# Reordering the second-round gate and layer-norm work on the scalar and vector engines

A Trainium2 kernel in raw Bass, reviewed for correctness before it was run.

## The reference

~~~python
import numpy as np
import jax
import jax.numpy as jnp
def _softmax(x, axis=-1):
    return jax.nn.softmax(x, axis=axis)
def _gelu(x):
    return jax.nn.gelu(x, approximate=True)
def _silu(x):
    return jax.nn.silu(x)
def _sigmoid(x):
    return jax.nn.sigmoid(x)
def _layernorm(x, axis=-1, eps=1e-05):
    m = jnp.mean(x, axis=axis, keepdims=True)
    v = jnp.var(x, axis=axis, keepdims=True)
    return (x - m) / jnp.sqrt(v + eps)
def _scatter_add(tgt, idx, src, axis=0):
    return tgt.at[idx].add(src)
def _segment_sum(src, seg, n):
    return jax.ops.segment_sum(src, seg, n)
kernel_name = 'mk_gnn_resnorm_d1_gnn_r64_f66c49'
def setup_inputs(seed: int=0):
    np.random.seed(seed)
    _w = jnp.asarray
    def _rec_inputs():
        import jax
        import jax.numpy as jnp
        _gk = jax.random.key(seed)
        x = -0.000202 + 1 * jax.random.normal(jax.random.fold_in(_gk, 1), (100000, 128), jnp.float32)
        src = jax.random.randint(jax.random.fold_in(_gk, 2), (25000,), 0, 100000, jnp.int32)
        dst = jax.random.randint(jax.random.fold_in(_gk, 3), (25000,), 0, 100000, jnp.int32)
        _o = jnp.argsort(dst, stable=True)
        src = src[_o]
        dst = dst[_o]
        return (x, src, dst)
    x, src, dst = _rec_inputs()
    def _L0_gnn_setup():
        import jax, jax.numpy as jnp
        import numpy as np
        N_NODES = 50000
        N_EDGES = 12500
        H = 128
        T = 2
        key = jax.random.key(seed)
        ks = jax.random.split(key, 8)
        s = 0.05
        return {'h': jax.random.normal(ks[0], (N_NODES, H), jnp.float32), 'edges': jax.random.randint(ks[1], (N_EDGES, 2), 0, N_NODES, jnp.int64), 'W_msg': jax.random.normal(ks[2], (T, 2 * H, 2 * H), jnp.float32) * s, 'b_msg': jax.random.normal(ks[3], (T, 2 * H), jnp.float32) * s, 'W_ih': jax.random.normal(ks[4], (T, 3 * H, 2 * H), jnp.float32) * s, 'W_hh': jax.random.normal(ks[5], (T, 3 * H, H), jnp.float32) * s, 'b_ih': jax.random.normal(ks[6], (T, 3 * H), jnp.float32) * s, 'b_hh': jax.random.normal(ks[7], (T, 3 * H), jnp.float32) * s}
    _L0_gnn_all = _L0_gnn_setup()
    _L0_gnn_in = {k: v for k, v in _L0_gnn_all.items() if k in ('W_msg', 'b_msg', 'W_ih', 'W_hh', 'b_ih', 'b_hh')}
    del _L0_gnn_all
    return {'x': x, 'src': src, 'dst': dst, 'L0_gnn_W_msg': _L0_gnn_in['W_msg'], 'L0_gnn_b_msg': _L0_gnn_in['b_msg'], 'L0_gnn_W_ih': _L0_gnn_in['W_ih'], 'L0_gnn_W_hh': _L0_gnn_in['W_hh'], 'L0_gnn_b_ih': _L0_gnn_in['b_ih'], 'L0_gnn_b_hh': _L0_gnn_in['b_hh']}
def reference(x, src, dst, L0_gnn_W_msg, L0_gnn_b_msg, L0_gnn_W_ih, L0_gnn_W_hh, L0_gnn_b_ih, L0_gnn_b_hh):
    import jax
    import jax.numpy as jnp
    def _L0_gnn_ref(h, edges, W_msg, b_msg, W_ih, W_hh, b_ih, b_hh):
        import jax, jax.numpy as jnp
        import numpy as np
        N_NODES = 50000
        N_EDGES = 12500
        H = 128
        T = 2
        n_nodes, hd = h.shape
        src, dst = (edges[:, 0], edges[:, 1])
        deg = jax.ops.segment_sum(jnp.ones(edges.shape[0], h.dtype), dst, num_segments=n_nodes)
        has_msg = (deg > 0)[:, None]
        for t in range(W_msg.shape[0]):
            m_in = jnp.concatenate([h[src], h[dst]], axis=-1)
            m = m_in @ W_msg[t].T + b_msg[t]
            agg = jax.ops.segment_sum(m, dst, num_segments=n_nodes)
            gi = agg @ W_ih[t].T + b_ih[t]
            gh = h @ W_hh[t].T + b_hh[t]
            ir, iz, inn = (gi[:, :hd], gi[:, hd:2 * hd], gi[:, 2 * hd:])
            hr, hz, hn = (gh[:, :hd], gh[:, hd:2 * hd], gh[:, 2 * hd:])
            r = jax.nn.sigmoid(ir + hr)
            z = jax.nn.sigmoid(iz + hz)
            n = jnp.tanh(inn + r * hn)
            h_new = (1.0 - z) * n + z * h
            h = jnp.where(has_msg, h_new, h)
        return h
    edge_index_t = jnp.stack([src, dst], axis=1)
    x = _layernorm(x + _L0_gnn_ref(x, edge_index_t, L0_gnn_W_msg, L0_gnn_b_msg, L0_gnn_W_ih, L0_gnn_W_hh, L0_gnn_b_ih, L0_gnn_b_hh), axis=-1)
    return x
_drawn_inputs = setup_inputs
def setup_inputs(seed=0):
    import zlib
    import numpy as np
    out = dict(_drawn_inputs(seed))
    spreads = {}
    factors = {'L0_gnn_b_msg': 6.613, 'L0_gnn_b_ih': 5.745, 'L0_gnn_b_hh': 8.0}
    for name, (base, spread) in spreads.items():
        noise = np.random.default_rng([zlib.crc32(name.encode()), seed]).standard_normal(out[name].shape)
        drawn = base * np.exp(spread * noise) if base else spread * noise
        out[name] = jnp.asarray(drawn.astype(out[name].dtype))
    for name, factor in factors.items():
        out[name] = (out[name] * factor).astype(out[name].dtype)
    return out
~~~

## The kernel before

This version passed the check below.

Parts that the change does not touch are left out, as marked.

~~~python
from contextlib import ExitStack
import concourse.bass as bass
from concourse import mybir
P = 128
TILES = 4
SLOTS = P * TILES
RING = 4
WIDE = 8
LAG = 5
SCT_LAG = 2
LN_ROWS = 16
ACT_ROWS = 14
SKIP = float(1 << 20)
EPS = 1e-5
F32 = mybir.dt.float32
BF16 = mybir.dt.bfloat16
F32R = mybir.dt.float32r
I32 = mybir.dt.int32
ALU = mybir.AluOpType
ACT = mybir.ActivationFunctionType
def build(nc, x, src, dst, W_msg, b_msg, W_ih, W_hh, b_ih, b_hh, out):
    N, H = x.shape
    E = src.shape[0]
    assert H == P and W_msg.shape[0] == 2
    NB = -(-E // SLOTS)
    NT = NB * TILES
    EP = NB * SLOTS
    LAST = NB - 1
    BODIES1 = LAST // RING
    BODIES = LAST // WIDE
    assert NB == BODIES1 * RING + 1 == BODIES * WIDE + 1
    HALF = BODIES1 // 2
    FIRST_B = HALF * RING
    assert HALF >= 2 and BODIES1 - HALF >= 3 and SCT_LAG <= RING
    LN_FULL = N // (P * LN_ROWS)
    LN_TAIL_P = (N - LN_FULL * P * LN_ROWS) // LN_ROWS
    assert LN_TAIL_P * LN_ROWS + LN_FULL * P * LN_ROWS == N and 0 < LN_TAIL_P < P
    assert LN_FULL == 2 * (LAST - FIRST_B) == LAST
    CHUNKS = 2 * FIRST_B
    COPY = N // (CHUNKS * 16) * 16
    COPY_REST = N - COPY * CHUNKS
    assert 0 < COPY_REST < COPY and COPY_REST % 16 == 0
    LN_STEPS = 14
    assert LN_STEPS < LN_ROWS
    GUESS = float(0x5f3759df - (1 << 30) - (1 << 22))
    PAIRS_UP_TO = 2 * (LAST - 2 - FIRST_B) + 1
    assert PAIRS_UP_TO == LAST - 3
    GATES = 4 * P
    ctx = ExitStack()
    with ctx:
        def sb(name, shape, dt=F32):
            return ctx.enter_context(nc.sbuf_tensor(name, shape, dt))
        def sem(name):
            return ctx.enter_context(nc.semaphore(name))
        def sems(name, n):
            return [sem(f"{name}{k}") for k in range(n)]
        dst_s = nc.dram_tensor("dst_s", [EP + 2], I32, kind="Internal").ap()
        src_s = nc.dram_tensor("src_s", [EP], I32, kind="Internal").ap()
        h_table = nc.dram_tensor("h_table", [N, P], F32, kind="Internal").ap()
        xd_spill = nc.dram_tensor("xd_spill", [NB, P, SLOTS], F32, kind="Internal").ap()
        rows_d = nc.dram_tensor("rows_d", [3, EP], BF16, kind="Internal").ap()
        deg_d = nc.dram_tensor("deg_d", [1, EP], F32, kind="Internal").ap()
# ... lines 63 to 74 left out
        stage = [sb(f"stage{k}", [P, 2 * TILES], I32) for k in range(RING)]
        stage_out = [sb(f"stage_out{k}", [P, TILES], I32) for k in range(WIDE)]
        WA = [sb("WA0", [P, 3 * P]), sb("WA1", [P, 3 * P], F32R)]
        WA_lo = sb("WA_lo", [P, 3 * P], F32R)
        WD = [sb(f"WD{t}", [P, 3 * P]) for t in range(2)]
        WH = [sb("WH0", [P, 3 * P]), sb("WH1", [P, 3 * P], F32R)]
        WH_lo = sb("WH_lo", [P, 3 * P], F32R)
        WB = [sb(f"WB{t}", [96, GATES], BF16) for t in range(2)]
# ... lines 83 to 87 left out
        psS = [ctx.enter_context(nc.psum_tensor(f"psS{k}", [P, SLOTS], F32)) for k in range(2)]
        psD = [ctx.enter_context(nc.psum_tensor(f"psD{k}", [P, SLOTS], F32)) for k in range(2)]
        psG = [ctx.enter_context(nc.psum_tensor(f"psG{k}", [P, 2, GATES], F32)) for k in range(2)]
        with ExitStack() as first:
            def sb_1(name, shape):
                return first.enter_context(nc.sbuf_tensor(name, shape, F32))
# ... lines 94 to 102 left out
        xd = [sb(f"xd{k}", [P, TILES, P]) for k in range(RING)]
        y = [sb(f"y{k}", [P, TILES, P]) for k in range(WIDE)]
        hout = npre
        off = [0]
# ... lines 107 to 160 left out
        class Round:
            def __init__(self, p, wide):
# ... lines 163 to 177 left out
                self.updated = sem(f"updated_{p}")
        R1, R2 = Round("1", RING), Round("2", WIDE)
        ln_in = sems("ln_in", 4)
        ln_out = sems("ln_out", 4)
# ... lines 182 to 199 left out
        f_coef = sem("f_coef")
        f_done = sem("f_done")
        out_staged = sem("out_staged")
        final_out = sems("final_out", WIDE)
        block = ctx.enter_context(nc.Block())
        def known(b):
# ... lines 206 to 221 left out
        def round_2(eng, step):
            bodies(eng, step, WIDE, 0, BODIES)
            step(LAST, 0, BODIES)
        def uses(R, u, i):
# ... lines 226 to 347 left out
        def _(pool):
# ... lines 349 to 408 left out
            def scatter_2(b, u):
                wait_apart(pool, out_staged, b + 1)
                wait_apart(pool, f_done, b + 1)
                scatter(out, y[u][:, :, :].rearrange("p r f -> p (r f)"), stage_out[u], 0, final_out[u])
            for k in range(4):
                pool.wait_ge(ln_out[k], (LN_FULL // 4 + (k == 0)) * 16)
            def step_2(b, u, i):
                gather_2(b, u)
                if at_least(b, LAG):
                    scatter_2(b - LAG, (u - LAG) % WIDE)
            round_2(pool, step_2)
            for b in range(LAST - LAG + 1, LAST + 1):
                scatter_2(b, b % WIDE)
            for u in range(WIDE):
                pool.wait_ge(final_out[u], (BODIES + (u == 0)) * 16 * TILES)
        @block.tensor
        def _(pe):
# ... lines 426 to 476 left out
                    nc.tensor.transpose(psS[v][:, t * P:(t + 1) * P], srcbuf[k][:, t * P:(t + 1) * P], ident[:, :])
                for t in range(TILES):
                    last = nc.tensor.transpose(psD[v][:, t * P:(t + 1) * P], dstbuf[k][:, t * P:(t + 1) * P],
                                               ident[:, :])
                last.then_inc(R.turned, 1)
            def gates(R, w, b, u, i, groups=(0, 1)):
                v = u % 2
                pe.wait_ge(R.scanned, b + 1)
                pe.wait_ge(R.hT_ready, b + 1)
                if R is R2:
                    pe.wait_ge(a_hi_ready, b + 1)
                    pe.wait_ge(a_lo_ready, b + 1)
                pe.wait_ge(R.rows_in[u % RING], (uses(R, u, i) + 1) * (48 if R is R1 else 64))
                for g in groups:
                    q = 2 * b + g
                    if at_least(b, 1):
                        pe.wait_ge(R.npre_done, q - 1)
                    for t in range(2):
                        c = slice((2 * g + t) * P, (2 * g + t + 1) * P)
                        G = psG[g][:, t, :]
                        nc.tensor.matmul(G, degl[u % RING][:, c], WB[w][:, :], start=True, stop=False)
                        nc.tensor.matmul(G[:, 0:3 * P], dhT[v][:, c], WD[w][:, :], start=False, stop=False)
                        if R is R1:
                            nc.tensor.matmul(G[:, 0:3 * P], aT[v][:, c], WA[w][:, :], start=False, stop=False)
                            last = nc.tensor.matmul(G[:, P:4 * P], hT[v][:, c], WH[w][:, :], start=False, stop=True)
                        else:
                            h_hi = hT_hi[v]
                            nc.tensor.matmul(G[:, 0:3 * P], aT_hi[v][:, c], WA[w][:, :], start=False, stop=False)
                            nc.tensor.matmul(G[:, 0:3 * P], aT_hi[v][:, c], WA_lo[:, :], start=False, stop=False)
                            nc.tensor.matmul(G[:, 0:3 * P], aT_lo[v][:, c], WA[w][:, :], start=False, stop=False)
                            nc.tensor.matmul(G[:, P:4 * P], h_hi[:, c], WH[w][:, :], start=False, stop=False)
                            nc.tensor.matmul(G[:, P:4 * P], h_hi[:, c], WH_lo[:, :], start=False, stop=False)
                            last = nc.tensor.matmul(G[:, P:4 * P], hT_lo[v][:, c], WH[w][:, :], start=False, stop=True)
                    last.then_inc(R.gated, 1)
            def turn_next(R, b, u, i, dst_n):
                if not known(b) or b < LAST:
                    turn(R, b + 1, (u + 1) % R.wide, i + (u == R.wide - 1), dst_n)
            def step_a(b, u, i):
                turn_next(R1, b, u, i, 16 * TILES)
                gates(R1, 0, b, u, i)
            def step_b(b, u, i):
                gates(R1, 0, b, u, i, (0,))
                turn_next(R1, b, u, i, 16 * TILES)
                gates(R1, 0, b, u, i, (1,))
            turn(R1, 0, 0, 0, 16 * TILES)
            round_1(pe, step_a, step_b)
            def step_2(b, u, i):
                turn_next(R2, b, u, i, 1)
                gates(R2, 1, b, u, i)
            turn(R2, 0, 0, 0, 1)
            round_2(pe, step_2)
        @block.scalar
        def _(act):
            act.wait_ge(w_t, 1)
            for t in range(2):
                nc.scalar.activation(wihT[t][:, 0, :], psS[t][:, 0:3 * P], ACT.Copy)
                nc.scalar.activation(wihT[t][:, 1, :], psD[t][:, 0:3 * P], ACT.Copy)
                last = nc.scalar.activation(WH[t][:, :], psG[t][:, 0, 0:3 * P], ACT.Copy)
            last.then_inc(w_tc, 1)
            def evac(R, b, u):
                act.wait_ge(R.turned, b + 1)
                if at_least(b, 2):
                    act.wait_ge(R.gated, 2 * (b - 1))
                to = (hT if R is R1 else hT_hi)[u % 2]
                nc.scalar.activation(to[:, :], psD[u % 2][:, :], ACT.Copy).then_inc(R.hT_ready, 1)
            def a_high(b, u):
                act.wait_ge(R2.scan_a, b + 1)
                nc.scalar.activation(aT_hi[u % 2][:, :], aT[u % 2][:, :], ACT.Copy).then_inc(a_hi_ready, 1)
            def sigmoids(R, b, g):
                q = 2 * b + g
                act.wait_ge(R.gated, q + 1)
                if at_least(b, 1):
                    act.wait_ge(R.updated, q - 1)
                nc.scalar.activation(rz[g][:, :, :], psG[g][:, :, P:3 * P], ACT.Sigmoid).then_inc(R.rz_ready, 1)
            def tanhs(R, b, g):
                act.wait_ge(R.npre_done, 2 * b + g + 1)
                nc.scalar.activation(nn[g][:, :, :], npre[g][:, :, :], ACT.Tanh).then_inc(R.tanh_done, 1)
            def ln_apply(s, k, rows):
                act.wait_ge(ln_coef, s + 1)
                n, v = ln_p(s), k % 2
                for r in rows:
                    last = nc.scalar.activation(lnbuf[k][0:n, r, :], lnbuf[k][0:n, r, :], ACT.Identity,
                                                bias=small[v][0:n, 7, r:r + 1], scale=small[v][0:n, 6, r:r + 1])
                last.then_inc(ln_done, 1)
            def stage_h1(q, k, before):
                act.wait_ge(R1.updated, 2 * q + 2)
                if at_least(q, 4):
                    act.wait_ge(scattered[k], before * 16 * TILES)
                nc.scalar.activation(sctbuf[k][:, :], h1[:, cols(q)], ACT.Copy).then_inc(h1_staged, 1)
            def step_a(b, u, i):
                if at_least(b, 1):
                    tanhs(R1, b - 1, 1)
                evac(R1, b + 1, u + 1)
                sigmoids(R1, b, 0)
                tanhs(R1, b, 0)
                sigmoids(R1, b, 1)
            def step_b(b, u, i):
                for g in range(2):
                    q, k, before = stream(b, u, i, g)
                    if g == 0:
                        tanhs(R1, b - 1, 1)
                    else:
                        tanhs(R1, b, 0)
                        if not known(b) or b < LAST:
                            evac(R1, b + 1, u + 1)
                    if not known(q) or q <= PAIRS_UP_TO:
                        stage_h1(q, k, before)
                    elif g == 1:
                        stage_h1(b - 1, (b - 1) % 4, (b - 1) // 4)
                    sigmoids(R1, b, g)
                    if at_least(q, 1) and (not known(q) or q < LN_FULL):
                        ln_apply(q - 1, (k - 1) % 4, range(ACT_ROWS))
            evac(R1, 0, 0)
            round_1(act, step_a, step_b)
            tanhs(R1, LAST, 1)
            stage_h1(LAST, 0, LAST // 4)
            def load_h(b, u):
                if at_least(b, RING):
                    act.wait_ge(R2.updated, 2 * (b - RING) + 2)
                nc.scalar.activation(dstbuf[u % RING][:, :], h1[:, cols(b)], ACT.Copy)\
                  .then_inc(R2.dst_in[u % RING], 1)
            def f_sqrt(b, v):
                act.wait_ge(f_w, b + 1)
                nc.scalar.activation(small[v][:, 4, 0:TILES], small[v][:, 3, 0:TILES], ACT.Sqrt,
                                     bias=eps_col[:, :], scale=0.25).then_inc(f_sd, 1)
            def f_apply(b, u, tiles):
                act.wait_ge(f_coef, b + 1)
                v = u % 2
                for t in tiles:
                    last = nc.scalar.activation(y[u][:, t, :], y[u][:, t, :], ACT.Identity,
                                                bias=small[v][:, 7, t:t + 1], scale=small[v][:, 5, t:t + 1])
                if tiles[-1] == TILES - 1:
                    last.then_inc(f_done, 1)
            for u in range(RING):
                act.wait_ge(spilled[u], (BODIES1 + (u == 0)) * 16)
            for u in range(RING):
                load_h(u, u)
            for s in (LN_FULL - 1, LN_FULL):
                ln_apply(s, s % 4, range(ACT_ROWS))
            act.wait_ge(R1.gated, 2 * NB)
            evac(R2, 0, 0)
            for k in range(4):
                act.wait_ge(scattered[k], (LAST // 4 + (k == 0)) * 16 * TILES)
            a_high(0, 0)
            def step_2(b, u, i):
                if not known(b) or b < LAST:
                    evac(R2, b + 1, u + 1)
                if at_least(b, 1):
                    tanhs(R2, b - 1, 1)
                sigmoids(R2, b, 0)
                if not known(b) or b < LAST:
                    a_high(b + 1, u + 1)
                if at_least(b, 2):
                    f_sqrt(b - 2, (u - 2) % 2)
                tanhs(R2, b, 0)
                if at_least(b, 2):
                    f_apply(b - 2, (u - 2) % WIDE, (0, 1))
                sigmoids(R2, b, 1)
                if not known(b) or b + RING - 1 <= LAST and b >= 1:
                    load_h(b + RING - 1, u + RING - 1)
                if at_least(b, 2):
                    f_apply(b - 2, (u - 2) % WIDE, (2, 3))
            round_2(act, step_2)
            tanhs(R2, LAST, 1)
            for b in (LAST - 1, LAST):
                f_sqrt(b, b % 2)
                f_apply(b, b % WIDE, range(TILES))
        @block.vector
        def _(dve):
            links = [0]
            def link(ins):
                links[0] += 1
                ins.then_inc(prep_v, 1)
                dve.wait_ge(prep_v, links[0])
            for k in range(RING):
                nc.vector.memset(degl[k][0:64, :], 0.0)
                nc.vector.memset(degl[k][64:96, :], 1.0)
            last = nc.vector.memset(ones_f, 1.0)
            for k in range(2):
                nc.vector.memset(aT[k][:, SLOTS - 1:SLOTS], 0.0)
                nc.vector.memset(dhT[k][:, SLOTS - 1:SLOTS], 0.0)
            nc.vector.memset(carry[0:1, 0:1], 0.0)
            for k in range(4):
                nc.vector.memset(f_idx[k], 0.0)
            nc.vector.memset(f_same, 0.0)
            link(nc.vector.memset(f_out, 0.0))
            dve.wait_ge(idx_in, 8 * 16)
            for k in range(4):
                nc.vector.tensor_copy(f_idx[k][:, 0:P], raw_idx[k][:, 0:P])
                last = nc.vector.tensor_copy(f_idx[k][0:NT - P, P:2 * P], raw_idx[k][0:NT - P, P:2 * P])
            link(last)
            link(nc.vector.tensor_tensor(f_same, f_idx[0], f_idx[1], ALU.is_equal))
            nc.vector.tensor_tensor(f_prev, f_idx[0], f_idx[3], ALU.is_equal)
            for c in range(2):
                h = slice(c * P, (c + 1) * P)
                nc.vector.tensor_scalar(f_head[:, h], f_idx[0][:, h], f_idx[3][:, c * P:c * P + 1], None,
                                        ALU.is_equal)
            link(nc.vector.tensor_scalar(f_node, f_idx[0], 0.0, None, ALU.max))
            nc.vector.scalar_tensor_tensor(out=f_out, in0=f_same, scalar=SKIP, in1=f_node,
                                           op0=ALU.mult, op1=ALU.add).then_inc(idx_f, 1)
            dve.wait_ge(idx_t, 1)
            for k in range(3):
                last = nc.vector.tensor_copy(
                    idx_all[:, :, k, :], psG[k % 2][:, k // 2, 0:NT].rearrange("p (b t) -> p b t", t=TILES))
            link(last)
            def stage_idx(b, u, ready, scat=False):
                d, a = (stage_out, slice(2, 3)) if scat else (stage, slice(0, 2))
                nc.vector.tensor_copy(d[u][:, :].rearrange("p (b k t) -> p b k t", b=1, t=TILES),
                                      idx_all[:, bass.ds(b, 1), a, :]).then_inc(ready, 1)
            for u in range(RING):
                stage_idx(u, u, staged)
            for c in range(2):
                h = slice(c * P, (c + 1) * P)
                last = nc.vector.tensor_tensor_scan(f_local[:, h], f_prev[:, h], ones_f[:, h], 0.0,
                                                    ALU.mult, ALU.add)
            last.then_inc(ends_ready, 1)
            dve.wait_ge(consts, 3)
            link(nc.vector.tensor_tensor(sel[:, :], ident[:, 0:3], ident[:, 32:35], ALU.add))
            nc.vector.tensor_tensor(sel[:, :], sel[:, :], ident[:, 64:67], ALU.add).then_inc(idx_ready, 1)
            dve.wait_ge(ends_row, 1)
            link(nc.vector.tensor_copy(ends[0:1, :], psS[0][0:1, :]))
            nc.vector.tensor_tensor_scan(carry[0:1, 1:2 * P + 1], ends[0:1, 2 * P:4 * P], ends[0:1, 0:2 * P], 0.0,
                                         ALU.mult, ALU.add).then_inc(carry_row, 1)
            dve.wait_ge(carry_in, 1)
            link(nc.vector.tensor_copy(carry_col, psD[0][:, 0:2]))
            for c in range(2):
                h = slice(c * P, (c + 1) * P)
                last = nc.vector.scalar_tensor_tensor(out=f_deg[:, h], in0=f_head[:, h], scalar=carry_col[:, c:c + 1],
                                                      in1=f_local[:, h], op0=ALU.mult, op1=ALU.add)
            link(last)
            nc.vector.tensor_copy(b_same, f_prev)
            link(nc.vector.tensor_copy(b_hi, f_deg))
            nc.vector.tensor_tensor(b_lo, f_deg, b_hi, ALU.subtract).then_inc(deg_ready, 1)
            dve.wait_ge(w_in, 2 * 7 * 16)
            for t in range(2):
                for c in range(2):
                    last = nc.vector.tensor_copy(bm_rep[t][:, c, :], bm_col[t][:, c:c + 1].broadcast_to([P, 96]))
            last.then_inc(bm_ready, 1)
            dve.wait_ge(w_tc, 1)
            dve.wait_ge(idx_ready, 1)
            dve.wait_ge(w_c, 1)
            for t in range(2):
                nc.vector.tensor_copy(WA[t][:, :], psS[t][:, 0:3 * P])
                if t == 1:
                    nc.vector.tensor_tensor(WH_lo[:, :], psG[t][:, 0, 0:3 * P], WH[t][:, :].bitcast(F32), ALU.subtract)
                nc.vector.tensor_copy(WD[t][:, :], psD[t][:, 0:3 * P])
                B, bi, bh = bias_f[t], bih_rep[t], bhh_rep[t]
                nc.vector.tensor_copy(B[0:64, 0:3 * P], psG[t][0:64, 1, 0:3 * P])
                nc.vector.memset(B[0:64, 3 * P:4 * P], 0.0)
                nc.vector.tensor_copy(B[64:96, 0:P], bi[64:96, 2 * P:3 * P])
                nc.vector.tensor_tensor(B[64:96, P:3 * P], bi[64:96, 0:2 * P], bh[64:96, 0:2 * P], ALU.add)
                link(nc.vector.tensor_copy(B[64:96, 3 * P:4 * P], bh[64:96, 2 * P:3 * P]))
                if t == 1:
                    nc.vector.tensor_tensor(WA_lo[:, :], psS[t][:, 0:3 * P], WA[t][:, :].bitcast(F32), ALU.subtract)
                rem = B
                for k in range(3):
                    link(nc.vector.tensor_copy(part[t][k][0:96, :], rem[0:96, :]))
                    if k < 2:
                        link(nc.vector.tensor_tensor(rest[t][k][0:96, :], rem[0:96, :], part[t][k][0:96, :],
                                                     ALU.subtract))
                        rem = rest[t][k]
                link(nc.vector.tensor_scalar(pick[t][0][0:96, :], part[t][0][0:96, :], sel[0:96, 0:1], None, ALU.mult))
                link(nc.vector.scalar_tensor_tensor(out=pick[t][1][0:96, :], in0=part[t][1][0:96, :],
                                                    scalar=sel[0:96, 1:2], in1=pick[t][0][0:96, :],
                                                    op0=ALU.mult, op1=ALU.add))
                last = nc.vector.scalar_tensor_tensor(out=WB[t][:, :], in0=part[t][2][0:96, :],
                                                      scalar=sel[0:96, 2:3], in1=pick[t][1][0:96, :],
                                                      op0=ALU.mult, op1=ALU.add)
            last.then_inc(w_ready, 1)
            def scan_src(R, b, u, i):
                v = u % 2
                dve.wait_ge(R.rows_in[u % RING], (uses(R, u, i) + 1) * (48 if R is R1 else 64))
                dve.wait_ge(R.turned, b + 1)
                if at_least(b, 2):
                    dve.wait_ge(R.gated, 2 * (b - 1))
                if at_least(b, 1):
                    dve.wait_ge(R.scan_a, b)
                nc.vector.tensor_tensor_scan(aT[v][:, :], same[u % RING][:, :], psS[v][:, :],
                                             aT[1 - v][:, SLOTS - 1:SLOTS], ALU.mult, ALU.add).then_inc(R.scan_a, 1)
            def scan_dst(R, b, u):
                v = u % 2
                dve.wait_ge(R.hT_ready, b + 1)
                if R is R1:
                    if at_least(b, 1):
                        dve.wait_ge(R.scanned, b)
                    nc.vector.tensor_tensor_scan(dhT[v][:, :], same[u % RING][:, :], psD[v][:, :],
                                                 dhT[1 - v][:, SLOTS - 1:SLOTS], ALU.mult, ALU.add)\
                      .then_inc(R.scanned, 1)
                else:
                    nc.vector.tensor_tensor(dhT[v][:, :], deg_rep[u % RING][:, :], psD[v][:, :], ALU.mult)\
                      .then_inc(R.scanned, 1)
            def h_low(b, u):
# ... lines 769 to 772 left out
            def a_low(b, u):
                v = u % 2
                dve.wait_ge(a_hi_ready, b + 1)
                nc.vector.tensor_tensor(aT_lo[v][:, :], aT[v][:, :], aT_hi[v][:, :].bitcast(F32), ALU.subtract)\
                  .then_inc(a_lo_ready, 1)
            def gate_hn(R, b, g):
                dve.wait_ge(R.rz_ready, 2 * b + g + 1)
                nc.vector.tensor_tensor(npre[g][:, :, :], rz[g][:, :, 0:P], psG[g][:, :, 3 * P:4 * P],
                                        ALU.mult).then_inc(R.rh_done, 1)
            def add_inn(R, b, g):
                dve.wait_ge(R.rh_done, 2 * b + g + 1)
                nc.vector.tensor_tensor(npre[g][:, :, :], npre[g][:, :, :], psG[g][:, :, 0:P],
                                        ALU.add).then_inc(R.npre_done, 1)
            def candidate(R, b, g):
                gate_hn(R, b, g)
                add_inn(R, b, g)
            def h_minus_n(R, b, u, g):
                h = dstbuf[u % RING][:, g * 2 * P:(g + 1) * 2 * P].rearrange("p (t f) -> p t f", t=2)
                dve.wait_ge(R.tanh_done, 2 * b + g + 1)
# ... lines 792 to 799 left out
            def update(R, b, u, g, to, between=None):
                h_minus_n(R, b, u, g)
                if between:
                    between()
# ... lines 804 to 863 left out
                if at_least(q, 4):
                    dve.wait_ge(scattered[k], before * 16 * TILES)
                stage_idx(q, k, sct_staged, scat=True)
            def step_a(b, u, i):
                next_indices(b, u, i)
                scan_src(R1, b + 1, (u + 1) % RING, i + (u == RING - 1))
                if at_least(b, 1):
                    update(R1, b - 1, u - 1, 1, h1_group(b - 1, 1))
                candidate(R1, b, 0)
                scan_dst(R1, b + 1, u + 1)
                update(R1, b, u, 0, h1_group(b, 0))
                candidate(R1, b, 1)
            def step_b(b, u, i):
                more = not known(b) or b < LAST
                if not known(b) or b + RING <= LAST:
                    next_indices(b, u, i)
                for g in range(2):
                    q, k, before = stream(b, u, i, g)
                    if not known(q) or q <= PAIRS_UP_TO:
                        sct_indices(q, k, before)
                    elif g == 1:
                        sct_indices(b - 1, (b - 1) % 4, (b - 1) // 4)
                    streams = not known(q) or q < LN_FULL
                    if streams:
                        ln_stats(q, k, before, range(LN_STEPS))
                    if more and g == 1:
                        scan_src(R1, b + 1, (u + 1) % RING, i + (u == RING - 1))
                        scan_dst(R1, b + 1, u + 1)
                    tail = (lambda: ln_stats(q, k, before, range(LN_STEPS, LN_ROWS))) if streams else None
                    if g == 0:
                        update(R1, b - 1, u - 1, 1, h1_group(b - 1, 1), tail)
                    else:
                        update(R1, b, u, 0, h1_group(b, 0), tail)
                    candidate(R1, b, g)
                    if streams and at_least(q, 1):
                        ln_apply(q - 1, (k - 1) % 4)
            dve.wait_ge(w_ready, 1)
            scan_src(R1, 0, 0, 0)
            scan_dst(R1, 0, 0)
            round_1(dve, step_a, step_b)
            update(R1, LAST, 0, 1, h1_group(LAST, 1))
            sct_indices(LAST, 0, LAST // 4)
            for u in range(RING):
                stage_idx(u, u, staged2)
            ln_stats(LN_FULL, 0, LN_FULL // 4, range(LN_ROWS))
            ln_apply(LN_FULL - 1, (LN_FULL - 1) % 4)
            for c in range(LN_STEPS):
                ln_chain_step(LN_FULL, 0, c)
            ln_apply(LN_FULL, 0)
            dve.wait_ge(R1.scanned, NB)
            for k in range(2):
                last = nc.vector.memset(aT[k][:, SLOTS - 1:SLOTS], 0.0)
            link(last)
            for u in range(RING):
                dve.wait_ge(scattered[u], (LAST // 4 + (u == 0)) * 16 * TILES)
            dve.wait_ge(ln_done, LN_FULL + 1)
            for k in range(4):
                dve.wait_ge(ln_out[k], (LN_FULL // 4 + (k == 0)) * 16)
            def residual(b, u, i, g):
                k = u % RING
                if g == 0:
                    dve.wait_ge(xd_in[k], uses(R2, u, i) * 16 + 16)
                    if not known(i) or i > 0:
                        dve.wait_ge(final_out[u], i * 16 * TILES)
                dve.wait_ge(R2.updated, 2 * b + g + 1)
                nc.vector.tensor_tensor(y[u][:, 2 * g:2 * g + 2, :], hout[g][:, :, :], xd[k][:, 2 * g:2 * g + 2, :],
                                        ALU.add)\
                  .then_inc(y_done, 1)
            def y_stats(b, u, g):
                dve.wait_ge(y_done, 2 * b + g + 1)
                for t in (2 * g, 2 * g + 1):
                    last = nc.vector.bn_stats(st[u % 2][:, t, :], y[u][:, t, :])
                if g == 1:
                    last.then_inc(f_bn, 1)
            def moments_1(b, v):
                S, T = small[v][:, :, 0:TILES], st[v][:, 0:TILES, :]
                dve.wait_ge(f_bn, b + 1)
                if at_least(b, 2):
                    dve.wait_ge(f_done, b - 1)
                nc.vector.tensor_tensor(S[:, 0, :], T[:, :, 1], T[:, :, 4], ALU.add)
                nc.vector.tensor_tensor(S[:, 1, :], T[:, :, 1], T[:, :, 4], ALU.subtract)
                nc.vector.tensor_tensor(S[:, 2, :], T[:, :, 2], T[:, :, 5], ALU.add).then_inc(f_sum, 1)
            def moments_2(b, v):
                S = small[v][:, :, 0:TILES]
                dve.wait_ge(f_sum, 2 * b + 1)
                nc.vector.tensor_tensor(S[:, 1, :], S[:, 1, :], S[:, 1, :], ALU.mult).then_inc(f_sum, 1)
            def moments_3(b, v):
                S = small[v][:, :, 0:TILES]
                dve.wait_ge(f_sum, 2 * b + 2)
                nc.vector.scalar_tensor_tensor(out=S[:, 3, :], in0=S[:, 2, :], scalar=4.0 / P, in1=S[:, 1, :],
                                               op0=ALU.mult, op1=ALU.add).then_inc(f_w, 1)
            def finish_1(b, v):
                dve.wait_ge(f_sd, b + 1)
                nc.vector.reciprocal(small[v][:, 5, 0:TILES], small[v][:, 4, 0:TILES]).then_inc(f_rs, 1)
            def finish_2(b, v):
                S = small[v][:, :, 0:TILES]
                dve.wait_ge(f_rs, b + 1)
                nc.vector.scalar_tensor_tensor(out=S[:, 7, :], in0=S[:, 0, :], scalar=-0.5, in1=S[:, 5, :],
                                               op0=ALU.mult, op1=ALU.mult).then_inc(f_coef, 1)
            def step_2(b, u, i):
                more = not known(b) or b < LAST
                prev = at_least(b, 1)
                pu, pi = (u - 1) % WIDE, i - (u == 0)
                if not known(b) or b + RING <= LAST:
                    dve.wait_ge(R2.src_in[u % RING], (uses(R2, u, i) + 1) * 16 * TILES)
                    stage_idx(b + RING, u % RING, staged2)
                if not known(i) or i > 0:
                    dve.wait_ge(final_out[u], i * 16 * TILES)
                stage_idx(b, u, out_staged, scat=True)
                if more:
                    scan_src(R2, b + 1, u + 1 if u + 1 < WIDE else 0, i + (u + 1 == WIDE))
                if prev:
                    h_minus_n(R2, b - 1, pu, 1)
                gate_hn(R2, b, 0)
                if more:
                    h_low(b + 1, u + 1)
                add_inn(R2, b, 0)
                if more:
                    scan_dst(R2, b + 1, u + 1)
                if prev:
                    times_z(R2, b - 1, 1)
                if more:
                    a_low(b + 1, u + 1)
                if prev:
                    plus_n(R2, b - 1, 1, hout[1][:, :, :])
                if at_least(b, 2):
                    finish_1(b - 2, u % 2)
                if prev:
                    residual(b - 1, pu, pi, 1)
                if at_least(b, 2):
                    finish_2(b - 2, u % 2)
                h_minus_n(R2, b, u, 0)
                if prev:
                    y_stats(b - 1, pu, 1)
                times_z(R2, b, 0)
                if prev:
                    moments_1(b - 1, pu % 2)
                plus_n(R2, b, 0, hout[0][:, :, :])
                if prev:
                    moments_2(b - 1, pu % 2)
                gate_hn(R2, b, 1)
                residual(b, u, i, 0)
                add_inn(R2, b, 1)
                if prev:
                    moments_3(b - 1, pu % 2)
                y_stats(b, u, 0)
            scan_src(R2, 0, 0, 0)
            h_low(0, 0)
            scan_dst(R2, 0, 0)
            a_low(0, 0)
            round_2(dve, step_2)
            update(R2, LAST, 0, 1, hout[1][:, :, :])
            residual(LAST, 0, BODIES, 1)
            y_stats(LAST, 0, 1)
            moments_1(LAST, 0)
            moments_2(LAST, 0)
            moments_3(LAST, 0)
            for b in (LAST - 1, LAST):
                finish_1(b, b % 2)
                finish_2(b, b % 2)
_INS = ["x", "src", "dst", "L0_gnn_W_msg", "L0_gnn_b_msg", "L0_gnn_W_ih", "L0_gnn_W_hh", "L0_gnn_b_ih", "L0_gnn_b_hh"]
def kernel(**inputs):
    import numpy as np
    import concourse.bacc as bacc
    from concourse import mybir as mb
    from concourse.bass_utils import run_bass_kernel_spmd as run
    nc = bacc.Bacc("TRN2", target_bir_lowering=False, num_devices=1)
    arrays, args = {}, []
    for name in _INS:
        a = np.ascontiguousarray(inputs[name])
        arrays[f"in_{name}"] = a
        args.append(nc.dram_tensor(f"in_{name}", a.shape, mb.dt.from_np(a.dtype), kind="ExternalInput").ap())
    out = nc.dram_tensor("out_rows", arrays["in_x"].shape, mb.dt.float32, kind="ExternalOutput").ap()
    build(nc, *args, out)
    r = run(nc, [arrays], core_ids=[0])
    return r.results[0]["out_rows"]
~~~

## The change

The change shortens the critical path of each second-round step. On the scalar engine, the second sigmoid group now runs before the first tanh, and the final normalisation runs as one four-tile block at the end of the step. On the vector engine, the second group's reset-gate product and add move up between the finishing operations of earlier blocks, so PSUM is released to the tensor engine sooner and semaphore latency is hidden behind independent work.

~~~diff
--- before.py
+++ after.py
@@ -598,16 +598,15 @@
             def f_sqrt(b, v):
                 act.wait_ge(f_w, b + 1)
                 nc.scalar.activation(small[v][:, 4, 0:TILES], small[v][:, 3, 0:TILES], ACT.Sqrt,
                                      bias=eps_col[:, :], scale=0.25).then_inc(f_sd, 1)
-            def f_apply(b, u, tiles):
+            def f_apply(b, u):
                 act.wait_ge(f_coef, b + 1)
                 v = u % 2
-                for t in tiles:
+                for t in range(TILES):
                     last = nc.scalar.activation(y[u][:, t, :], y[u][:, t, :], ACT.Identity,
                                                 bias=small[v][:, 7, t:t + 1], scale=small[v][:, 5, t:t + 1])
-                if tiles[-1] == TILES - 1:
-                    last.then_inc(f_done, 1)
+                last.then_inc(f_done, 1)
             for u in range(RING):
                 act.wait_ge(spilled[u], (BODIES1 + (u == 0)) * 16)
             for u in range(RING):
                 load_h(u, u)
@@ -627,21 +626,19 @@
                 if not known(b) or b < LAST:
                     a_high(b + 1, u + 1)
                 if at_least(b, 2):
                     f_sqrt(b - 2, (u - 2) % 2)
+                sigmoids(R2, b, 1)
                 tanhs(R2, b, 0)
-                if at_least(b, 2):
-                    f_apply(b - 2, (u - 2) % WIDE, (0, 1))
-                sigmoids(R2, b, 1)
                 if not known(b) or b + RING - 1 <= LAST and b >= 1:
                     load_h(b + RING - 1, u + RING - 1)
                 if at_least(b, 2):
-                    f_apply(b - 2, (u - 2) % WIDE, (2, 3))
+                    f_apply(b - 2, (u - 2) % WIDE)
             round_2(act, step_2)
             tanhs(R2, LAST, 1)
             for b in (LAST - 1, LAST):
                 f_sqrt(b, b % 2)
-                f_apply(b, b % WIDE, range(TILES))
+                f_apply(b, b % WIDE)
         @block.vector
         def _(dve):
             links = [0]
             def link(ins):
@@ -985,28 +982,28 @@
                 if more:
                     a_low(b + 1, u + 1)
                 if prev:
                     plus_n(R2, b - 1, 1, hout[1][:, :, :])
-                if at_least(b, 2):
-                    finish_1(b - 2, u % 2)
                 if prev:
                     residual(b - 1, pu, pi, 1)
                 if at_least(b, 2):
+                    finish_1(b - 2, u % 2)
+                gate_hn(R2, b, 1)
+                if at_least(b, 2):
                     finish_2(b - 2, u % 2)
-                h_minus_n(R2, b, u, 0)
                 if prev:
                     y_stats(b - 1, pu, 1)
+                h_minus_n(R2, b, u, 0)
+                add_inn(R2, b, 1)
+                if prev:
+                    moments_1(b - 1, pu % 2)
                 times_z(R2, b, 0)
                 if prev:
-                    moments_1(b - 1, pu % 2)
+                    moments_2(b - 1, pu % 2)
                 plus_n(R2, b, 0, hout[0][:, :, :])
                 if prev:
-                    moments_2(b - 1, pu % 2)
-                gate_hn(R2, b, 1)
+                    moments_3(b - 1, pu % 2)
                 residual(b, u, i, 0)
-                add_inn(R2, b, 1)
-                if prev:
-                    moments_3(b - 1, pu % 2)
                 y_stats(b, u, 0)
             scan_src(R2, 0, 0, 0)
             h_low(0, 0)
             scan_dst(R2, 0, 0)
~~~

## The check

The check is the build for the chip, then a run in the instruction-level simulator with its race detector on. The run must end, and the outputs must be finite and agree with the reference within bounds. The ways it can end:

A. it passes
B. a data race: two accesses to the same memory (SBUF, PSUM or DRAM) that nothing orders, a PSUM bank conflict among them
C. a semaphore race: a wait that different increments can meet, or an increment or clear that is not ordered with a wait and can change what the wait sees
D. deadlock or hang: instructions wait on each other for ever, whether the build finds the cycle, the simulator stops, or the run times out
E. NaN or inf turns up in an output or on the way
F. wrong values: finite, but they differ from the reference by more than the check allows
G. a read of memory that was never written or still holds another tile's data, or an access out of bounds
H. the build refuses the kernel: no space, an operand or instruction that the hardware rules do not allow, or a check of the builder such as low-precision accumulation
I. the chip stops the program with an error

## The review, before the run

With E = 25000 and SLOTS = 512, NB = 49, LAST = 48 and BODIES = 6. Only round 2 on ACT and DVE changes.

**Deadlock, checked.**
- In step b, `sigmoids(R2, b, 1)` needs `gated` 2b+2 and `updated` 2b. The second comes from `plus_n(R2, b - 1, 1, ...)`.
- DVE reaches that `plus_n` waiting on ACT directly only for `tanh_done` 2b, `rz_ready` 2b+1, `hT_ready` b+2 and `a_hi_ready` b+2. ACT issues all of these earlier in the step.
- `gate_hn(R2, b, 1)` then gets `rz_ready` 2b+2, `finish_1(b-2)` gets `f_sd` b-1, and `h_minus_n(b, 0)` gets `tanh_done` 2b+1.
- `f_apply(b-2)` comes last on ACT and needs `f_coef` b-1, which DVE reaches without needing that `f_apply`. There is no cycle.

**Counts, checked.**
- `tanh_done`, `rz_ready`, `npre_done`, `updated` and `y_done` are still raised in (b,0), (b,1) order.
- `f_done` still rises once per block, after tile 3.
- The epilogue handles blocks 47 and 48. `moments_1(48)` waits for `f_done` 47, which `f_apply(46)` in step 48 supplies.

**PSUM, checked.** `psG[1]` is read by the sigmoid, then by `gate_hn` (`rz_ready`), then by `add_inn` (`rh_done`). PE rewrites it only after `npre_done`. Releasing it earlier exposes no remaining reader.

**rz and nn, checked.**
- `sigmoids(b, 1)` overwrites `rz[1]` after `updated` 2b, so z of block b-1 has been used.
- At b = 0 that wait is skipped. The earlier `stage_h1(LAST, ...)` on ACT already waited for `R1.updated` 98, which covers the last round-1 reader.
- `tanhs(b, 1)` waits for `add_inn(b, 1)`, which follows the wait on `plus_n(b-1, 1)`.

**small, st and y, checked.**
- Slot v is rewritten by `moments_1(b-1)` only after `f_done` b-2.
- The `f_bn`, `f_sum` and `f_rs` waits still cover each read after write.
- `y[u]` is guarded by `final_out[u]`.

**npre[1], the place that deserves the least trust.** `hout = npre` makes `hout[1]` and `npre[1]` the same bytes.
- `residual(b - 1, pu, pi, 1)` reads `hout[1]`, and `gate_hn(R2, b, 1)` writes `npre[1]`.
- Before the change, `y_stats(b - 1, pu, 1)` stood between them. Its `dve.wait_ge(y_done, 2 * b + g + 1)`, with b-1 and g = 1, waits for `y_done` 2b, which is that residual's own increment. The residual had therefore finished before `gate_hn` started.
- Now the order is residual, `finish_1`, `gate_hn`, `finish_2`, `y_stats`, so the `y_done` wait comes after the overwrite.
- `finish_1` waits for `f_sd`, which comes from a square root for block b-2. `gate_hn` waits for `rz_ready` 2b+2. Its sigmoid waited for `updated` 2b, an event before the residual rather than after it. Neither proves the residual complete.
- At b = 1 `finish_1` is absent, so residual(0,1) and gate_hn(1,1) are adjacent.
- Only program order on DVE remains. The Trainium skill's VectorE page shows that consecutive Vector instructions are not a visibility fence for read after write. Here the pair is a write after a read, which a streaming engine would probably survive, so values should stay right.
- A detector that asks for a semaphore chain from the completion of the read would report it. In the visible DVE code the old version kept reuses like this one behind a wait on a later DVE increment. For group 0, `y_stats(b, u, 0)` still separates residual(b,0) from gate_hn(b+1,0).

**Numerics and build.** No formula, shape or dtype changes, and no new buffer is allocated. NaN, wrong values and refusal at build are unlikely.

The outcome turns on whether same-engine program order counts as ordering for a write after a read. The lost wait makes a race report slightly more likely than a pass.

Chances: A 40%, B 52%, C 2%, D 2%, E 0.5%, F 2%, G 0.5%, H 0.5%, I 0.5%.

Forecast: B

## The result

The version failed with a data race.

~~~text
RaceCondition: Single-core race (core 0)
WRITE(npre1) without proper synchronization with prior op READ(npre1) which is DVE instruction #2573, but this WRITE is only synchronized with DVE instructions through #2572.
Prior Instruction I-9985 : DVE TensorTensor wait:S[updated_2]>=2 out=[dt.float32@y0_set+256:[[512, 128], [1, 256]]] in=[dt.float32@npre1_set:[[256, 128], [1, 256]], dt.float32@xd0_set+256:[[512, 128], [1, 256]]] op=AluOpType.add  update:S[y_done]++1
Current Instruction I-9987 : DVE TensorTensor wait:S[rz_ready_2]>=4 out=[dt.float32@npre1_set:[[256, 128], [1, 256]]] in=[dt.float32@rz1_set:[[512, 128], [256, 2], [1, 128]], dt.float32@psG1_set+384:[[1024, 128], [512, 2], [1, 128]]] op=AluOpType.mult  update:S[rh_done_2]++1
~~~

## The repair

A later version passed the same check. Against the failing version:

~~~diff
--- before.py
+++ after.py
@@ -981,23 +981,23 @@
                     times_z(R2, b - 1, 1)
                 if more:
                     a_low(b + 1, u + 1)
                 if prev:
                     plus_n(R2, b - 1, 1, hout[1][:, :, :])
                 if prev:
                     residual(b - 1, pu, pi, 1)
                 if at_least(b, 2):
                     finish_1(b - 2, u % 2)
+                if prev:
+                    y_stats(b - 1, pu, 1)
                 gate_hn(R2, b, 1)
                 if at_least(b, 2):
                     finish_2(b - 2, u % 2)
-                if prev:
-                    y_stats(b - 1, pu, 1)
                 h_minus_n(R2, b, u, 0)
                 add_inn(R2, b, 1)
                 if prev:
                     moments_1(b - 1, pu % 2)
                 times_z(R2, b, 0)
                 if prev:
                     moments_2(b - 1, pu % 2)
                 plus_n(R2, b, 0, hout[0][:, :, :])
                 if prev:
~~~

## Which parts matter

Each of these was run through the same check:

- only the part of the repair at lines 990 to 990 (from `gate_hn(R2, b, 1)`) of the failing version: failed with a data race ("RaceCondition: Single-core race (core 0) / WRITE(st0) without proper synchronization with prior op WRITE(st0) which is DVE instruction #2574, but this WRITE is only synchronized with DVE instructions through #2573. / Prior Instruction I-9987 : DVE BNStats wait:S[y_done]>=2 out=[dt.float32@st0_set+12:[[96, 128], [1, 6]]] in=[dt.float32@y0_set+256:[[512, 128], [1, 128]]] ")
- only the part of the repair at lines 993 to 994 (from `if prev:`) of the failing version: failed with a data race, as before

## Why

**The shared bytes.** `hout = npre` makes `hout[1]` and `npre[1]` the same buffer. In round 2, `plus_n(R2, b - 1, 1, hout[1][:, :, :])` puts the new state there. `residual(b - 1, pu, pi, 1)` reads it, and `gate_hn(R2, b, 1)` then overwrites it as `npre[1]`.

**The trip.** The prior instruction waits for `S[updated_2]>=2`. The residual's `dve.wait_ge(R2.updated, 2 * b + g + 1)` gives 2 for block 0, group 1. The current instruction waits for `S[rz_ready_2]>=4`. In `gate_hn`, 2b+g+1 = 4 for block 1, group 1. The pair is therefore residual(0,1) and gate_hn(1,1), both issued in step b = 1, where `finish_1` is skipped.

**Why the tool stops at #2572.** The sigmoid that raises `rz_ready` to 4 first waited for `R.updated` at q-1 = 2. That increment belongs to `plus_n` of block 0, group 1, which stands directly before the residual. The residual's own wait is on the same value. No chain that reaches the overwrite thus comes from a DVE instruction later than `plus_n`, which is one instruction before the residual, #2573. Nothing `gate_hn` waits for comes from the residual's `y_done` increment.

**What ordered the pair before.** `y_stats(b - 1, pu, 1)` stood ahead of `gate_hn(R2, b, 1)`. With block b-1 and g = 1 it waits for `y_done` at 2b. When residual(b-1,1) is issued, 2b-1 residuals precede it, so the count reaches 2b only when that residual completes. A wait in the DVE stream holds everything behind it, so the overwrite came after the read had finished. The change moved `gate_hn` above that wait.

**The repair.** It moves the call back in front of `gate_hn`, as an insertion and a deletion.
- The insertion alone no longer gives the `npre1` report. It fails later, on `st0`, because `y_stats` now appears twice in a step. Its report names a BNStats waiting `S[y_done]>=2` as #2574, right behind the residual. The second copy rewrites the same statistics with no wait on the first.
- The deletion alone fails as before, since `gate_hn` still has no wait for `y_done` at 2b ahead of it.

So the insertion cures the fault and the deletion only removes the duplicate it would create. This is a real ordering on the completion of the read, not a silencing of the check. The statistics in `y_stats` touch neither `npre` nor `hout`; only its wait matters here. A bare `dve.wait_ge(y_done, 2 * b)` under `if prev:` before `gate_hn` should serve as well (not run).

The repair leaves the scalar-engine reorder, the whole-block `f_apply` and the other moves on DVE as they were, and the result passes. Apart from the move of `gate_hn` ahead of the `y_done` wait, which the repair undoes, they are not part of the fault.

**Not settled.** The tool reports one pair. For b ≥ 2, `finish_1` stands in between, but its `f_sd` wait traces back to `moments_3` of block b-2, before the residual. The same race should recur there, though no run shows it separately.

## On a chip

Harm is unlikely but not excluded: both instructions run on the one Vector queue and cover the 256 elements in the same ascending order, so the later write would probably trail the earlier read. The Trainium skill's VectorE page measures stale data for a same-engine read after write without a semaphore, but gives no measurement for a write after a read. Nothing shown ran this version on a chip.

## The review in hindsight

The review forecast B and named the exact pair. The deciding step was "Now the order is residual, `finish_1`, `gate_hn`, `finish_2`, `y_stats`, so the `y_done` wait comes after the overwrite." It reached this by noticing `hout = npre` and by asking which wait had separated read from overwrite in the old order. It then rejected the remaining candidates: `updated` 2b is "an event before the residual rather than after it", which is what the tool says in numbers, #2572 against #2573. It also picked out b = 1, the trip reported. The remaining doubt, whether program order on one engine counts for a write after a read, was stated openly and held the chance to 52%; the run answers that this detector does not accept it.

## What to carry to other kernels

When instructions on one engine are reordered, list for each moved write the last reader of those bytes, through every alias, and find the wait on that reader's own increment or on that of a later compute instruction of the same engine, or the explicit drain, that still stands between the reader and the write. Such a wait may sit inside a helper that touches other buffers, as the `y_done` wait in `y_stats` did, so moving code past a helper can drop an ordering. A chain through another engine counts only if it starts at or after the reader; here it started one instruction too early. In this run the race detector did not take program order on the Vector engine as ordering for a write after a read.
